# A change to a kernel

A Trainium2 kernel in raw Bass. Each change is traced through the code before it is run; then its result is given, and at the end why.

## The inputs

From the reference program:

~~~python
kernel_name = 'mk_seq_postln_d1_jaxref_r8_65c86a'
~~~

The reference program's inputs, by name, type and shape:

~~~text
L0_attn_hidden_states: float32 [2, 512, 512]
L0_attn_in_proj_w: float32 [18560, 512]
L0_attn_conv_w: float32 [10240, 1, 4]
L0_attn_conv_b: float32 [10240]
L0_attn_dt_bias: float32 [128]
L0_attn_D: float32 [128]
L0_attn_norm_w: float32 [8192]
L0_attn_out_proj_w: float32 [512, 8192]
L0_ffn_W_gate: float32 [1376, 512]
L0_ffn_W_up: float32 [1376, 512]
L0_ffn_W_down: float32 [512, 1376]
~~~

## The kernel

This version passes the check below. Parts that the changes do not touch are left out, as marked.

~~~python
from contextlib import ExitStack
import numpy as np
import concourse.bass as bass
from concourse import mybir
F32 = mybir.dt.float32
F32R = mybir.dt.float32r
ALU = mybir.AluOpType
ACT = mybir.ActivationFunctionType
P = 128
B, S, DM = 2, 512, 512
TOK = B * S
NCH = TOK // P
CPB = S // P
G, HG, HD = 8, 16, 64
NH = G * HG
GC = HG * HD
XT = GC // P
CT = XT + 2
KT = DM // P
TAPS = 4
FF = 1376
FT = -(-FF // P)
FR = FF - (FT - 1) * P
EPS = 1e-5
DT_MIN, DT_MAX = 0.001, 100.0
NCONST = 3
NSTAT = 5
S_DT, S_CS, S_ECS, S_DEC, S_CD = range(NSTAT)
HALO = 4
SPU = 2
TU = SPU * P
NU = NCH // SPU
JPS = CT // SPU
PIECE = KT * P
NPIECE = CT + XT
NST = 3
PRE = NPIECE
PASSES = ((0, 0), (0, 1), (1, 0))
assert CT % SPU == 0 and NPIECE % NST == 0
def build(nc, hid_t, hid_rows, w_pieces, w_dt, conv_wb, dt_bias, d_skip, norm_w,
          w_out, ffn_gate, ffn_up, ffn_down, neg_heads, identity, tri, last_row, out, cs_rows, stat_rows, sums):
    with ExitStack() as ctx:
        def sb(name, shape, dtype=F32):
            return ctx.enter_context(nc.sbuf_tensor(name, shape, dtype))
        def sb_shared(*specs):
            tensors = []
            for name, shape, dtype in specs[:-1]:
                with nc.sbuf_tensor(name, shape, dtype) as t:
                    tensors.append(t)
            return tensors + [sb(*specs[-1])]
        def ps(name, n):
            return ctx.enter_context(nc.psum_tensor(name, [P, n], F32))
        def sem(name):
            return ctx.enter_context(nc.semaphore(name))
# ... lines 55 to 64 left out
        acc = sb("acc", [P, DM])
        stat_flat = wo_flat[:, 0:G * NSTAT * NCH * HG]
        stat = stat_flat.rearrange("p (g q c h) -> p g q c h", g=G, q=NSTAT, c=NCH)
        gst = sb("gst", [P, NSTAT, NCH, HG])
        gnw = sb("gnw", [P, XT])
        dskip = sb("dskip", [P, NH])
        gdsk = sb("gdsk", [P, HG])
        ident = sb("ident", [P, P])
        triu = sb("triu", [P, P])
        E = sb("E", [P, 2, HG // 2, P])
        xT = sb("xT", [P, HG, HD])
        xdt = sb("xdt", [P, HG, HD])
        xds = sb("xds", [P, HG, HD])
        y = sb("y", [P, HG, HD])
        sg, yT_lo = sb_shared(("sg", [P, GC], F32), ("yT_lo", [P, XT, P], F32R))
        yT = sb("yT", [P, XT, P], F32R)
        prev = sb("prev", [P, HG, HD])
        bT = sb("bT", [P, P])
        cbm = sb("cbm", [P, P])
        cacc = sb("cacc", [P, 2, TU])
        ssq = sb("ssq", [P, 2])
        rstd = sb("rstd", [P, 2])
        ln_rstd = sb("ln_rstd", [P, CPB])
        expo = sb("expo", [P, 1])
        eps = sb("eps", [P, 1])
        bst = cbm[:, 0:CPB * 6].rearrange("p (c x) -> p c x", c=CPB)
        bag = sb("bag", [P, CPB, 2])
        cpar = sb("cpar", [P, 2, CT, TAPS + 1])
        ring = [ps("ring0", 512), ps("ring1", 512)]
        pT = ps("pT", 2 * 512)
        pS = ps("pS", 2 * 512)
        pY = ps("pY", 2 * 512)
        par_in = sem("par_in")
        const_in = sem("const_in")
        w_dt_in = sem("w_dt_in")
        hid_in = [sem("hid_in0"), sem("hid_in1")]
        cs_stored = sem("cs_stored")
        stage_in = [sem(f"stage_in{i}") for i in range(NST)]
        w_hi = sem("w_hi")
        w_split = sem("w_split")
        hid_split = sem("hid_split")
        hid_lo = sem("hid_lo")
        stat_stored = [sem("stat_stored0"), sem("stat_stored1")]
        gst_in = sem("gst_in")
        wo_in = sem("wo_in")
        acc_in = sem("acc_in")
        acc_stored = sem("acc_stored")
        rows_in = [sem("rows_in0"), sem("rows_in1")]
        e_in = [sem(f"e_in{h}") for h in range(2)]
        ffd_in = sem("ffd_in")
        out_stored = sem("out_stored")
        pre_pe = sem("pre_pe")
        pre_act = sem("pre_act")
        pre_dve = sem("pre_dve")
        conv_mm = sem("conv_mm")
        conv_tap0 = sem("conv_tap0")
        conv_step = sem("conv_step")
        conv_out = sem("conv_out")
        gate_mm = sem("gate_mm")
        gate_out = sem("gate_out")
        xt_mm = sem("xt_mm")
        cb_mm = sem("cb_mm")
        yoff_mm = sem("yoff_mm")
        st_mm = sem("st_mm")
        yd_mm = sem("yd_mm")
        yt_mm = sem("yt_mm")
        out_mm = sem("out_mm")
        xt_out = sem("xt_out")
        cb_out = sem("cb_out")
        bt_out = sem("bt_out")
        seg_done = sem("seg_done")
        exp_done = sem("exp_done")
        score_done = sem("score_done")
        yoff_used = sem("yoff_used")
        y_off = sem("y_off")
        y_diag = sem("y_diag")
        y_done = sem("y_done")
        sq_done = sem("sq_done")
        yt_out = sem("yt_out")
        yt_lo = sem("yt_lo")
        acc_done = sem("acc_done")
        st_dec = sem("st_dec")
        st_done = sem("st_done")
        xdt_done = sem("xdt_done")
        xds_done = sem("xds_done")
        xd_done = sem("xd_done")
        gdsk_done = sem("gdsk_done")
        cpar_in = [sem("cpar_in0"), sem("cpar_in1")]
        gnw_in = sem("gnw_in")
        wo_hi = sem("wo_hi")
        wo_lo = sem("wo_lo")
        rs_step = sem("rs_step")
        rs_done = sem("rs_done")
        pool_const = sem("pool_const")
        f_mm = sem("f_mm")
        f_act = sem("f_act")
        f_dve = sem("f_dve")
        f_t = sem("f_t")
        f_tc = sem("f_tc")
        f_lo = sem("f_lo")
        f_down = sem("f_down")
        f_bn = sem("f_bn")
        f_rs = sem("f_rs")
        f_rst = sem("f_rst")
        f_ln = sem("f_ln")
        f_res = sem("f_res")
        def heads(col):
            return col.unsqueeze(2).broadcast_to((P, HG, HD))
        w_dt_raw = prev[:, 0:8, :].rearrange("p a b -> p (a b)").rearrange("p (k h) -> p k h", k=KT)
        z = y[:, :, :].rearrange("p h d -> p (h d)")
        dt = E[:, 1, :, :].rearrange("p j l -> p (j l)")
        csf = xds[:, :, :].rearrange("p h d -> p (h d)")
        ez, ez1, ln_ez1 = [wo_flat[:, 2 * XT * DM - (i + 1) * GC:2 * XT * DM - i * GC] for i in range(3)]
        assert KT * TOK <= 2 * XT * DM - 3 * GC and G * NSTAT * NCH * HG <= 2 * XT * DM - 3 * GC
        def hview(t):
            return t[:, 0:GC].rearrange("p (h d) -> p h d", h=HG)
        def ring_users(s, fronts=True):
            c = [("c", s, (s % SPU) * JPS + i) for i in range(JPS)]
            g = [("g", s, h) for h in range(2)]
            if s == 0:
                parts = [c[:2], c[2:3], [c[3], g[0], c[4], g[1]]]
            elif s % CPB == 0:
                parts = [c[:2], c[2:3], [g[0], c[3], g[1], c[4]]]
            elif s < NCH - 1:
                parts = [c[:2], [], [c[2], g[0], c[3], g[1], c[4]]]
            else:
                parts = [c[:2], [], [g[0], c[2], g[1], c[3], c[4]]]
            return parts if fronts else [[x for x in p if x[0] == "g"] for p in parts]
        def follows(g, s):
            return s > 0 or not (isinstance(g, int) and g == 0)
        assert JPS == 5
        def spaced(s, users, pieces):
            k = 3 if s == NCH - 1 else 0
            order, left = list(users[:k]), pieces
            for x in users[k:]:
                order += left[:1] + [x]
                left = left[1:]
                if s == 0 and x[0] != "c" or x == ("c", 0, CT // SPU - 1):
                    done = sum(y[0] == "w" for y in order)
                    order += [("w", 0, t) for t in range(done, min(done + XT // 4, XT))]
            if s == 0:
                order += [("w", 0, t) for t in range(sum(y[0] == "w" for y in order), XT)]
            return order + left
        def cjob(g, s, t):
            return g * (NU * CT) + (CT * (1 + s // SPU) + t + 1)
        def cpar_count(g, u):
            assert NU % 2 == 0
            return g * (16 * NU // 2) + 16 * (u // 2 + 1)
        def piece(g, i):
            return g * NPIECE + (PRE + i + 1)
        ring_seq = [x for s in range(NCH) for part in ring_users(s) for x in part]
        NR = len(ring_seq)
        assert NR % 2 == 0
        ring_at = {k: i for i, k in enumerate(ring_seq)}
        def split_dst(i):
            if i < CT:
                return [wc[:, x, :, i * P:(i + 1) * P] for x in range(2)]
            return [wg[:, x, :, (i - CT) * P:(i - CT + 1) * P] for x in range(2)]
# ... lines 223 to 227 left out
        def pieces_in(g, s, last):
            if s == 0:
                return [(g - 1, i) for i in pieces_of_slot[0]]
            return [(g, i) for i in pieces_of_slot[s]]
        FF0 = PRE + (G - 1) * NPIECE
        FFP = pieces_of_slot[NCH - 1][-1] + 1
        NFP = 2 * B * FT
        LN_SETS = [tuple(range(b * CPB, (b + 1) * CPB)) for b in range(B)] + [(c,) for c in range(NCH)]
        LN_BEFORE = [sum(len(x) for x in LN_SETS[:i]) for i in range(len(LN_SETS))]
        sil = xds[:, :, :].rearrange("p h d -> p (h d)")
        NX = 2 * CT * TU // DM
        row_tiles = list(range(NX // 2)) + list(range(NX - (NCH - NX // 2), NX))
        rows = [xbuf[:, i * DM:(i + 1) * DM] for i in row_tiles]
        EARLY_ROWS = NX // 2
# ... lines 242 to 244 left out
        def ff_rows(t):
            return P if t < FT - 1 else FR
        def x1_after(i):
            return [CPB + 2 * (i - 2), CPB + 2 * (i - 2) + 1] if 2 <= i < 2 + CPB // 2 else []
        def ffd(t):
            return down_tiles[t][0:ff_rows(t), :]
        def hT(t):
            return wo_room[0:ff_rows(t), t // XT, t % XT, :]
        assert S == DM == 4 * P and len(down_tiles) >= FT and EARLY_ROWS > CPB
        block = ctx.enter_context(nc.Block())
        @block.sync
        def _(sp):
            sp.dma_start(hid_raw[:, 0:2, :], hid_t[:, 0:2, :]).then_inc(hid_in[0], 16)
            sp.dma_start(w_dt_raw, w_dt).then_inc(w_dt_in, 16)
            sp.dma_start(hid_raw[:, 2:4, :], hid_t[:, 2:4, :]).then_inc(hid_in[1], 16)
            sp.dma_start(xT[:, 0:2, :].rearrange("p a b -> p (a b)"),
                         dt_bias.broadcast_to((P, NH))).then_inc(par_in, 16)
            sp.dma_start(xdt[:, 0:2, :].rearrange("p a b -> p (a b)"),
                         neg_heads.broadcast_to((P, NH))).then_inc(par_in, 16)
            sp.dma_start(dskip[:, :], d_skip.broadcast_to((P, NH))).then_inc(par_in, 16)
            def load_piece(g, i, count):
                at = (PRE + i) % NST
                sp.wait_ge(w_split, count)
                sp.dma_start(stage[:, at, :, :], w_pieces[bass.ds(g, 1), i].rearrange("o p k c -> (o p) k c")
                             ).then_inc(stage_in[at], 16)
            for i in range(2):
                load_piece(0, i, 0)
            sp.dma_start(triu[:, :], tri).then_inc(const_in, 16)
            sp.dma_start(bT[:, :], last_row).then_inc(const_in, 16)
            sp.dma_start(ident[:, :], identity).then_inc(const_in, 16)
            def load_cpar(g, u):
                sp.dma_start(cpar[:, u % 2, :, :].rearrange("p t k -> p (t k)"),
                             conv_wb[bass.ds(g, 1)].rearrange("o p t k -> (o p) (t k)")).then_inc(cpar_in[u % 2], 16)
            load_cpar(0, 0)
            load_cpar(0, 1)
            for i in range(2, CT):
                load_piece(0, i, max(0, i + 1 - NST))
            sp.dma_start(acc[:, :], hid_rows[:, 0, :]).then_inc(acc_in, 16)
            sp.wait_ge(pre_act, 4)
            for g in range(G):
                sp.dma_start(cs_rows[g].rearrange("c j l -> j c l"), E[g * HG:(g + 1) * HG, 0, :, :]
                             ).then_inc(cs_stored, 16)
            for i in range(CT, CT + 2):
                load_piece(0, i, i + 1 - NST)
            sp.wait_ge(pre_act, 7)
            stat_dst, stat_src = stat_rows.rearrange("g p n -> p g n"), stat_flat.rearrange("p (g n) -> p g n", g=G)
            sp.dma_start(stat_dst[:, 0:1, :], stat_src[:, 0:1, :]).then_inc(stat_stored[0], 16)
            def spread(g, s):
                for h in range(2):
                    src = cs_rows[bass.ds(g, 1), s, h * (HG // 2):(h + 1) * (HG // 2), :]
                    src = src.rearrange("o j l -> o (j l)").broadcast_to((P, HG // 2 * P))
                    sp.dma_start(E[:, h, :, :].rearrange("p j l -> p (j l)"), src).then_inc(e_in[h], 16)
            def load_ff_piece(i):
                t = (i // 2) % FT
                r = ff_rows(t)
                at = (PRE + i) % NST
                sp.wait_ge(w_split, FF0 + i + 1 - NST)
                src = (ffn_gate, ffn_up)[i % 2]
                sp.dma_start(stage[:, at, :, 0:r], src[:, :, t * P:t * P + r]).then_inc(stage_in[at], 16)
            def load_gst(g):
                if not (isinstance(g, int) and g == 0):
                    sp.wait_ge(wo_lo, g)
                sp.dma_start(gnw[:, :], norm_w[bass.ds(g, 1)].rearrange("o p t -> (o p) t")).then_inc(gnw_in, 16)
                sp.wait_ge(xds_done, g * NCH)
                sp.wait_ge(st_done, g * NCH)
                sp.dma_start(gst[:, :, :, :].rearrange("p q c h -> p (q c h)"),
                             stat_rows[bass.ds(g, 1)].rearrange("o p n -> (o p) n")).then_inc(gst_in, 16)
            sp.wait_ge(cs_stored, 16 * G)
            spread(0, 0)
            sp.wait_ge(stat_stored[0], 16)
            load_gst(0)
            for i in range(CT + 2, pieces_of_slot[0][2]):
                load_piece(0, i, i + 1 - NST)
            sp.dma_start(stat_dst[:, 1:G, :], stat_src[:, 1:G, :]).then_inc(stat_stored[1], 16)
            def group(g, last):
                for s in range(NCH):
                    if s:
                        sp.wait_ge(yd_mm, g * NCH + s)
                        spread(g, s)
                    u = s // SPU + 2
                    if s % SPU == 0 and not (last and u >= NU):
                        sp.wait_ge(conv_out, g * (NU * CT) + (u - 1) * CT)
                        load_cpar(g + u // NU, u % NU)
                    if last and s == NCH - 2:
                        for c in range(EARLY_ROWS):
                            sp.dma_start(rows[c], sums[:, c, :]).then_inc(rows_in[0], 16)
                    for g1, i in pieces_in(g, s, last)[0 if s else 2:]:
                        if last and s:
                            load_ff_piece(i)
                        else:
                            load_piece(g1 + 1, i, piece(g1, i - NST))
                    if s == 0:
                        if follows(g, s):
                            sp.wait_ge(out_mm, g * NCH)
                        else:
                            sp.wait_ge(stat_stored[1], 16)
                        sp.dma_start(wo_raw, w_out[bass.ds(g, 1)].rearrange("o p k c -> (o p) k c")
                                     ).then_inc(wo_in, 16)
                    if follows(g, s):
                        sp.wait_ge(acc_done, g * NCH + s)
                        sp.dma_start(sums[:, (s - 1) % NCH, :], acc[:, :]).then_inc(acc_stored, 16)
                        sp.wait_ge(acc_stored, g * (16 * NCH) + 16 * s)
                        src = hid_rows if isinstance(g, int) and g == 0 else sums
                        sp.dma_start(acc[:, :], src[:, s, :]).then_inc(acc_in, 16)
                if not last:
                    for i in pieces_of_slot[0][:2]:
                        load_piece(g + 1, i, piece(g, i - NST))
                    load_gst(g + 1)
                    sp.wait_ge(yd_mm, g * NCH + NCH)
                    spread(g + 1, 0)
            group(0, False)
            with sp.Fori(1, G - 1) as g:
                group(g, False)
            group(G - 1, True)
            for i in range(FFP, FFP + 2):
                load_ff_piece(i)
# ... lines 361 to 375 left out
        def _(pool):
            pool.memset(expo[:, :], -0.5).then_inc(pool_const, 1)
            pool.memset(eps[:, :], EPS).then_inc(pool_const, 1)
            pool.wait_ge(pool_const, 2)
            def split_lo(dst, at, count, r=P):
                pool.wait_ge(w_hi, count)
                pool.tensor_tensor(dst[1], stage[:, at, :, 0:r], dst[0].bitcast(F32), ALU.subtract
                                   ).then_inc(w_split, 1)
            def lo_of(g, i):
                split_lo(split_dst(i), (PRE + i) % NST, piece(g, i))
            def rs(n_plus_1, s):
                k = s % 2
                pool.wait_ge(sq_done, n_plus_1)
                pool.tensor_tensor(rstd[:, k:k + 1], ssq[:, k:k + 1], eps[:, :], ALU.add
                                   ).then_inc(rs_step, 1)
                pool.wait_ge(rs_step, n_plus_1)
                pool.tensor_tensor(rstd[:, k:k + 1], rstd[:, k:k + 1], expo[:, :], ALU.pow
                                   ).then_inc(rs_done, 1)
            def ln_rs(i):
                k = len(LN_SETS[i])
                pool.wait_ge(f_bn, 2 * (LN_BEFORE[i] + k))
                pool.tensor_tensor(ln_rstd[:, 0:k].unsqueeze(2), bag[:, 0:k, 1:2],
                                   eps[:, :].unsqueeze(1).broadcast_to((P, k, 1)), ALU.add).then_inc(f_rst, 1)
                pool.wait_ge(f_rst, i + 1)
                pool.tensor_tensor(ln_rstd[:, 0:k], ln_rstd[:, 0:k], expo[:, :].broadcast_to((P, k)), ALU.pow
                                   ).then_inc(f_rs, 1)
# ... lines 402 to 404 left out
            def group(g, last):
                pool.wait_ge(xd_done, g * NCH)
                pool.tensor_copy(gdsk[:, :], dskip[:, bass.ds(g * HG, HG)]).then_inc(gdsk_done, 1)
                pool.wait_ge(gdsk_done, g + 1)
                pool.wait_ge(gst_in, g * 16 + 16)
                for s in range(NCH):
                    n = g * NCH + s
                    pieces = pieces_in(g, s, last)
                    if s == 0 and pieces:
                        lo_of(*pieces[0])
                    pool.wait_ge(xt_out, n + 1)
                    pool.wait_ge(yd_mm, n)
                    pool.tensor_tensor(xdt[:, :, :], xT[:, :, :], heads(gst[:, S_DT, s, :]), ALU.mult
                                       ).then_inc(xdt_done, 1)
                    pool.wait_ge(xdt_done, n + 1)
                    pool.wait_ge(st_mm, n)
                    pool.tensor_tensor(xds[:, :, :], xdt[:, :, :], heads(gst[:, S_DEC, s, :]), ALU.mult
                                       ).then_inc(xds_done, 1)
                    pool.tensor_tensor(xT[:, :, :], xT[:, :, :], heads(gdsk[:, :]), ALU.mult
                                       ).then_inc(xd_done, 1)
                    if follows(g, s):
                        rs(n, (s - 1) % NCH)
                    if s % CPB:
                        pool.wait_ge(st_done, n)
                        pool.wait_ge(yoff_mm, g * (NCH - 2) + s - s // CPB)
                        pool.tensor_tensor(prev[:, :, :], prev[:, :, :], heads(gst[:, S_CD, s, :]), ALU.mult
                                           ).then_inc(st_dec, 1)
                    if last and s == NCH - 1:
                        ln_rs(0)
                    for x in pieces[1 if s == 0 else 0:]:
                        lo_of(*x)
            group(0, False)
            with pool.Fori(1, G - 1) as g:
                group(g, False)
            group(G - 1, True)
            def ff_split(i):
                r = ff_rows((i // 2) % FT)
                split_lo([d[:, :, 0:r] for d in split_dst(i % NPIECE)], (PRE + i) % NST, FF0 + i + 1, r)
# ... lines 443 to 456 left out
        def _(act):
            def split_hi(dst, at, count, r=P):
                act.wait_ge(stage_in[at], 16 * count)
                act.activation(dst[0], stage[:, at, :, 0:r], ACT.Copy).then_inc(w_hi, 1)
            for h in range(2):
# ... lines 462 to 464 left out
            def tap0(job, t, ub, k):
                act.wait_ge(conv_mm, job)
                if not isinstance(job, int) or job > 2:
                    act.wait_ge(conv_out, job - 2)
                act.activation(cacc[:, t % 2, :], ring[k % 2][:, HALO:HALO + TU], ACT.Identity,
                               scale=cpar[:, ub, t, TAPS - 1:TAPS], bias=cpar[:, ub, t, TAPS:TAPS + 1]
                               ).then_inc(conv_tap0, 1)
            def silu_conv(job, t, ub):
                act.wait_ge(conv_step, 3 * job)
                act.activation(xc[:, ub, t, :], cacc[:, t % 2, :], ACT.Silu).then_inc(conv_out, 1)
            def split_hi_of(g, i):
                if i < CT:
                    act.wait_ge(conv_mm, cjob(g, NCH - 2 * SPU, i))
                else:
                    act.wait_ge(gate_mm, g * (2 * NCH) + 2 * NCH)
                k = PRE + i
                split_hi(split_dst(i), k % NST, g * (NPIECE // NST) + (k // NST + 1))
            def scale_wo(g, t):
                act.wait_ge(wo_in, g * 16 + 16)
                act.wait_ge(gnw_in, g * 16 + 16)
                act.activation(wo[:, 0, t, :], wo_raw[:, t, :], ACT.Identity, scale=gnw[:, t:t + 1]
                               ).then_inc(wo_hi, 1)
            def ring_out(g, s, users, between=None):
                ub, pending = (s // SPU + 1) % 2, None
                for x in users + [None]:
# ... lines 490 to 494 left out
                    if x and x[0] == "c":
                        tap0(cjob(g, s, x[2]), x[2], ub, ring_at[x])
                    elif x and x[0] == "g":
                        gate(g * NCH + s, s, x[2])
                    elif x and x[0] == "p":
                        split_hi_of(x[1], x[2])
                    elif x:
                        scale_wo(g, x[2])
                    if pending is not None:
                        silu_conv(cjob(g, s, pending), pending, ub)
                    pending = x[2] if x and x[0] == "c" else None
            def pre_pieces(a, b):
                for i in range(a, b):
                    split_hi(split_dst(i), i % NST, i // NST + 1)
            pre_pieces(0, 3)
            act.wait_ge(pre_dve, 1)
            act.activation(sg[:, :], z, ACT.Abs).then_inc(pre_act, 1)
            act.wait_ge(pre_act, 1)
            act.activation(ez, sg[:, :], ACT.Exp, scale=-1.0).then_inc(pre_act, 1)
            act.wait_ge(cpar_in[0], 16)
            tap0(1, 0, 0, 0)
            pre_pieces(3, 4)
            act.wait_ge(pre_dve, 2)
            act.activation(ln_ez1, ez1, ACT.Ln).then_inc(pre_act, 1)
            tap0(2, 1, 0, 1)
            silu_conv(1, 0, 0)
            pre_pieces(4, 6)
            tap0(3, 2, 0, 2)
            silu_conv(2, 1, 0)
            pre_pieces(6, 7)
            act.wait_ge(pre_pe, 4)
            act.activation(E[:, 0, :, :].rearrange("p j l -> p (j l)"), pY[:, :], ACT.Copy
                           ).then_inc(pre_act, 1)
            tap0(4, 3, 0, 3)
            silu_conv(3, 2, 0)
            pre_pieces(7, 9)
            dview = [stat[:, :, q, :, :] for q in range(NSTAT)]
            act.wait_ge(pre_dve, 11)
            act.activation(dview[S_ECS], dview[S_CS], ACT.Exp).then_inc(pre_act, 1)
            act.activation(dview[S_CD], dview[S_CD], ACT.Exp).then_inc(pre_act, 1)
            act.activation(dview[S_DEC], dview[S_DEC], ACT.Exp).then_inc(pre_act, 1)
            pre_pieces(9, CT)
            for t in range(4, CT):
                tap0(t + 1, t, 0, t)
                silu_conv(t, t - 1, 0)
                if t == CT - 2:
                    pre_pieces(CT, CT + 2)
            pre_pieces(CT + 2, pieces_of_slot[0][0])
            silu_conv(CT, CT - 1, 0)
            def y_transposed_out(n):
                act.wait_ge(yt_mm, n)
                act.wait_ge(out_mm, n - 1)
                act.activation(yT[:, :, :].rearrange("p a b -> p (a b)"), pT[:, :], ACT.Copy
                               ).then_inc(yt_out, 1)
            def y_square(n, s):
                act.wait_ge(yt_mm, n)
                act.activation(y[:, :, :].rearrange("p h d -> p (h d)"),
                               y[:, :, :].rearrange("p h d -> p (h d)"), ACT.Square,
                               scale=GC ** -0.5, accum_out=ssq[:, s % 2:s % 2 + 1]).then_inc(sq_done, 1)
            def gate(n, s, h):
                act.wait_ge(y_done, n)
                act.wait_ge(out_mm, n)
                act.wait_ge(gate_mm, n * 2 + h + 1)
                act.activation(sg[:, h * 512:(h + 1) * 512], ring[ring_at["g", s, h] % 2][:, :],
                               ACT.Silu).then_inc(gate_out, 1)
            def group(g, last):
                for s in range(NCH):
                    n = g * NCH + s
                    fronts = not (last and s >= NCH - SPU)
                    first, early, mid = ring_users(s, fronts)
                    act.wait_ge(xt_mm, n + 1)
                    act.wait_ge(y_off, n)
                    act.activation(xT[:, :, :].rearrange("p h d -> p (h d)"), pT[:, :], ACT.Copy
                                   ).then_inc(xt_out, 1)
                    if s % SPU == 0 and first:
                        act.wait_ge(cpar_in[(s // SPU + 1) % 2], cpar_count(g, s // SPU + 1))
                    pieces = [("p",) + x for x in pieces_in(g, s, last)]
                    if s == 0:
                        first, early, pieces = pieces[:1] + first, early + pieces[1:], []
                    ring_out(g, s, first, (lambda: y_transposed_out(n)) if follows(g, s) else None)
                    if follows(g, s):
                        y_square(n, (s - 1) % NCH)
                    ring_out(g, s, early)
                    for h in range(2):
                        act.wait_ge(seg_done, n * 2 + h + 1)
                        act.activation(E[:, h, :, :], E[:, h, :, :], ACT.Exp).then_inc(exp_done, 1)
                    ring_out(g, s, spaced(s, mid, pieces))
            group(0, False)
            with act.Fori(1, G - 1) as g:
                group(g, False)
            group(G - 1, True)
            def ff_split(i):
                r = ff_rows((i // 2) % FT)
                if i >= NPIECE:
                    act.wait_ge(f_mm, i - NPIECE + 1)
                k = FF0 + i
                split_hi([d[:, :, 0:r] for d in split_dst(i % NPIECE)], k % NST, k // NST + 1, r)
            def x1_hi(c):
                act.wait_ge(f_t, c + 1)
                act.activation(hid[:, 0, :, c * P:(c + 1) * P],
                               ring[c % 2][:, :].rearrange("p (k t) -> p k t", k=KT), ACT.Copy).then_inc(f_tc, 1)
# ... lines 596 to 616 left out
        def _(dve):
# ... lines 618 to 621 left out
            row = lambda t: t[:, 0:2, :].rearrange("p a b -> p (a b)").unsqueeze(1).broadcast_to((P, NCH, NH))
            def taps(job, t, ub, k, first):
                for d in range(1, TAPS):
                    if d == 1:
                        dve.wait_ge(conv_tap0, job)
                    else:
                        dve.wait_ge(conv_step, (job - 1) * 3 + (d - 1))
                    lo = d if first else 0
                    o = cacc[:, t % 2, lo:TU]
                    dve.scalar_tensor_tensor(out=o, in0=ring[k % 2][:, HALO - d + lo:HALO - d + TU],
                                             scalar=cpar[:, ub, t, TAPS - 1 - d:TAPS - d], in1=o,
                                             op0=ALU.mult, op1=ALU.add).then_inc(conv_step, 1)
            dve.wait_ge(par_in, 16 * NCONST)
            dve.wait_ge(pre_pe, 1)
            dve.tensor_tensor(z.rearrange("p (c h) -> p c h", c=NCH),
                              pS[:, :].rearrange("p (c h) -> p c h", c=NCH), row(xT), ALU.add
                              ).then_inc(pre_dve, 1)
            dve.wait_ge(cpar_in[0], 16)
            dve.wait_ge(pre_act, 2)
            dve.tensor_scalar(ez1, ez, 1.0, None, ALU.add).then_inc(pre_dve, 1)
            dve.wait_ge(pre_dve, 2)
            dve.tensor_scalar(dt, ez1, -1.0, 1e-30, ALU.add, ALU.max).then_inc(pre_dve, 1)
            dve.wait_ge(pre_dve, 3)
            dve.reciprocal(dt, dt).then_inc(pre_dve, 1)
            dve.wait_ge(pre_dve, 4)
            dve.tensor_tensor(dt, dt, ez, ALU.mult).then_inc(pre_dve, 1)
            dve.wait_ge(pre_dve, 5)
            dve.wait_ge(pre_act, 3)
            dve.tensor_tensor(dt, dt, ln_ez1, ALU.mult).then_inc(pre_dve, 1)
            dve.wait_ge(pre_dve, 6)
            dve.scalar_tensor_tensor(out=dt, in0=z, scalar=0.0, in1=dt, op0=ALU.max, op1=ALU.add
                                     ).then_inc(pre_dve, 1)
            dve.wait_ge(pre_dve, 7)
            dve.tensor_scalar(dt, dt, DT_MIN, DT_MAX, ALU.max, ALU.min).then_inc(pre_dve, 1)
            dve.wait_ge(pre_dve, 8)
            dve.tensor_tensor(ez.rearrange("p (c h) -> p c h", c=NCH), dt.rearrange("p (c h) -> p c h", c=NCH),
                              row(xdt), ALU.mult).then_inc(pre_dve, 1)
            taps(1, 0, 0, 0, True)
            taps(2, 1, 0, 1, True)
            dve.wait_ge(pre_pe, 2)
            dve.tensor_copy(csf, pS[:, :]).then_inc(pre_dve, 1)
            taps(3, 2, 0, 2, True)
            dve.wait_ge(pre_dve, 10)
            dve.wait_ge(pre_pe, 3)
            for g in range(G):
                def part(t):
                    return t.rearrange("p (c g h) -> p g c h", c=NCH, g=G)[:, g]
                dve.tensor_copy(stat[:, g, S_DT, :, :], part(dt))
                dve.tensor_copy(stat[:, g, S_CS, :, :], part(csf))
                dve.tensor_copy(stat[:, g, S_CD, :, :], part(pT[:, :]))
                k = dve.tensor_tensor(stat[:, g, S_DEC, :, :], part(pT[:, :]), part(csf), ALU.subtract)
                if g == G - 1:
                    k.then_inc(pre_dve, 1)
            def front(g, s, users):
                u = s // SPU + 1
                for t in [x[2] for x in users if x[0] == "c"]:
                    taps(cjob(g, s, t), t, u % 2, ring_at["c", s, t], u * TU % S == 0)
            for t in range(3, CT):
                taps(t + 1, t, 0, t, True)
            def finish_y(n, s):
                yv = y[:, :, :]
                dve.wait_ge(yd_mm, n)
                dve.wait_ge(y_off, n)
                dve.tensor_tensor(yv, hview(pY), yv, ALU.add).then_inc(y_diag, 1)
                dve.wait_ge(y_diag, n)
                dve.wait_ge(gate_out, n * 2)
                dve.tensor_tensor(yv, yv, sg[:, :].rearrange("p (h d) -> p h d", h=HG), ALU.mult
                                  ).then_inc(y_done, 1)
            def add_out(n, s, into=None):
                dve.wait_ge(out_mm, n)
                dve.wait_ge(rs_done, n)
                dve.wait_ge(acc_in, n * 16)
                dve.scalar_tensor_tensor(out=acc[:, :] if into is None else into, in0=pY[:, 0:DM],
                                         scalar=rstd[:, s % 2:s % 2 + 1], in1=acc[:, :],
                                         op0=ALU.mult, op1=ALU.add).then_inc(acc_done, 1)
            def y_low(n):
                dve.wait_ge(yt_out, n)
                dve.tensor_tensor(yT_lo[:, :, :], pT[:, :].rearrange("p (k t) -> p k t", k=XT),
                                  yT[:, :, :].bitcast(F32), ALU.subtract).then_inc(yt_lo, 1)
            dve.wait_ge(pre_act, 7)
            def group(g, last):
                for s in range(NCH):
                    n = g * NCH + s
                    fronts = not (last and s >= NCH - SPU)
                    first, early, mid = ring_users(s, fronts)
                    if follows(g, s):
                        finish_y(n, (s - 1) % NCH)
                    if s % SPU == 0 and fronts:
                        dve.wait_ge(cpar_in[(s // SPU + 1) % 2], cpar_count(g, s // SPU + 1))
                    dve.wait_ge(cb_mm, n + 1)
                    dve.wait_ge(score_done, n * 2)
                    dve.tensor_tensor(cbm[:, :], pS[:, 0:P], triu[:, :], ALU.mult).then_inc(cb_out, 1)
                    dve.tensor_copy(bT[:, :], pS[:, P:2 * P]).then_inc(bt_out, 1)
                    front(g, s, first)
                    if s == 0:
                        dve.wait_ge(gst_in, g * 16 + 16)
                    for h in range(2):
                        if h:
                            front(g, s, early)
                        dve.wait_ge(e_in[h], g * (16 * NCH) + 16 * (s + 1))
                        for j in range(HG // 2):
                            jj = h * (HG // 2) + j
                            ev = E[:, h, j, :]
                            k = dve.tensor_scalar(ev, ev, gst[:, S_CS, s, jj:jj + 1], 0.0,
                                                  ALU.subtract, ALU.min)
                        k.then_inc(seg_done, 1)
                        if h == 0 and follows(g, s):
                            y_low(n)
                    if s % CPB:
                        yv = y[:, :, :]
                        dve.wait_ge(yoff_mm, g * (NCH - 2) + s - s // CPB)
                        dve.wait_ge(yt_mm, n)
                        dve.wait_ge(sq_done, n)
                        dve.tensor_tensor(yv, hview(pS), heads(gst[:, S_ECS, s, :]), ALU.mult
                                          ).then_inc(yoff_used, 1)
                        dve.wait_ge(yoff_used, g * (NCH - 2) + s - s // CPB)
# ... lines 738 to 747 left out
                    nd = g * (NCH - 2) + s - s // CPB
                    k = 1 if mid[:1] and mid[0][0] == "c" else 2
                    front(g, s, mid[:k])
                    if s % CPB:
                        dve.wait_ge(st_dec, nd)
                        dve.wait_ge(st_mm, n + 1)
                        dve.tensor_tensor(prev[:, :, :], prev[:, :, :], hview(pS), ALU.add
                                          ).then_inc(st_done, 1)
                    else:
                        dve.wait_ge(st_mm, n + 1)
                        dve.tensor_copy(prev[:, :, :], hview(pS)).then_inc(st_done, 1)
# ... lines 759 to 775 left out
            with dve.Fori(1, G - 1) as g:
                group(g, False)
            group(G - 1, True)
            def x1_lo(c):
                dve.wait_ge(f_tc, c + 1)
                dve.tensor_tensor(hid[:, 1, :, c * P:(c + 1) * P],
                                  ring[c % 2][:, :].rearrange("p (k t) -> p k t", k=KT),
                                  hid[:, 0, :, c * P:(c + 1) * P].bitcast(F32), ALU.subtract).then_inc(f_lo, 1)
            def layernorms(i):
                chunks, before = LN_SETS[i], LN_BEFORE[i]
                dve.wait_ge(f_ln, before)
                for j, c in enumerate(chunks):
                    dve.bn_stats(bst[:, j, :], rows[c]).then_inc(f_bn, 1)
                for j, c in enumerate(chunks):
                    dve.wait_ge(f_bn, 2 * before + len(chunks) + j)
                    dve.bn_aggr(bag[:, j, :], bst[:, j, :]).then_inc(f_bn, 1)
                dve.wait_ge(f_rs, i + 1)
                for j, c in enumerate(chunks):
                    dve.tensor_scalar(rows[c], rows[c], bag[:, j, 0:1], ln_rstd[:, j:j + 1],
                                      ALU.subtract, ALU.mult).then_inc(f_ln, 1)
# ... lines 796 to 827 left out
        def _(pe):
# ... lines 829 to 835 left out
            mm.then_inc(pre_pe, 1)
            passes = [(k, a, b) for k in range(KT) for a, b in PASSES]
            def conv_job(t, k, u):
                t0 = u * TU
                lead = HALO if t0 % S else 0
                for i, (c, a, b) in enumerate(passes):
                    mm = pe.matmul(ring[k % 2][:, HALO - lead:HALO + TU], wc[:, a, c, t * P:(t + 1) * P],
                                   hid[:, b, c, t0 - lead:t0 + TU],
                                   start=(i == 0), stop=(i == len(passes) - 1))
                mm.then_inc(conv_mm, 1)
            def first_front(t):
                pe.wait_ge(w_split, t + 1)
                if t >= 2:
                    pe.wait_ge(conv_step, 3 * (t - 1))
                conv_job(t, t, 0)
            pe.wait_ge(hid_lo, 2)
            for t in range(2):
                first_front(t)
            pe.wait_ge(const_in, 16 * NCONST)
            pe.wait_ge(pre_dve, 9)
            for c in range(2):
                mm = pe.matmul(pS[:, c * 512:(c + 1) * 512], triu[:, :], ez[:, c * 512:(c + 1) * 512],
                               start=True, stop=True)
            mm.then_inc(pre_pe, 1)
            first_front(2)
            pe.wait_ge(pre_dve, 10)
            for c in range(2):
                mm = pe.matmul(pT[:, c * 512:(c + 1) * 512], bT[:, :], csf[:, c * 512:(c + 1) * 512],
                               start=True, stop=True)
            mm.then_inc(pre_pe, 1)
            for c in range(NCH):
                mm = pe.transpose(pY[:, c * P:(c + 1) * P], csf[:, c * P:(c + 1) * P], ident[:, :])
            mm.then_inc(pre_pe, 1)
            for t in range(3, CT):
                first_front(t)
            pe.wait_ge(pre_act, 4)
            pe.wait_ge(pre_dve, 11)
            def ring_free(g, i):
                if i >= 2:
                    kind, s, t = ring_seq[i - 2]
                else:
                    kind, s, t = ring_seq[i - 2 + NR]
                    assert kind == "c"
                    pe.wait_ge(conv_step, (g * (NU * CT) + (t + 1)) * 3)
                    return
                if kind == "c":
                    pe.wait_ge(conv_step, cjob(g, s, t) * 3)
                else:
                    pe.wait_ge(gate_out, g * (2 * NCH) + (2 * s + t + 1))
            def y_transposed(n, s):
                pe.wait_ge(y_done, n)
                pe.wait_ge(xt_out, n)
                for t in range(XT):
                    mm = pe.transpose(pT[:, t * P:(t + 1) * P],
                                      y[:, 2 * t:2 * t + 2, :].rearrange("p a b -> p (a b)"),
                                      ident[:, :])
                mm.then_inc(yt_mm, 1)
            def project(n, s):
                pe.wait_ge(yt_out, n)
                for t in range(XT):
                    for x in range(2):
                        pe.matmul(pY[:, 0:DM], yT[:, t, :], wo[:, x, t, :], start=(t == 0 and x == 0), stop=False)
                pe.wait_ge(yt_lo, n)
                for t in range(XT):
                    mm = pe.matmul(pY[:, 0:DM], yT_lo[:, t, :], wo[:, 0, t, :], start=False, stop=(t == XT - 1))
                mm.then_inc(out_mm, 1)
            def gate(g, n, s, h, fronts):
                if s == 0:
                    pe.wait_ge(w_split, piece(g - 1, NPIECE - 1))
                i = ring_at["g", s, h]
                if not fronts:
                    pe.wait_ge(gate_out, 2 * n + h)
                    pe.wait_ge(conv_step, 3 * cjob(g, NCH - SPU - 1, CT - 1))
                else:
                    ring_free(g, i)
                for m, (k, a, b) in enumerate(passes):
# ... lines 912 to 915 left out
            def ring_jobs(g, s, users, fronts):
                for kind, _, t in users:
                    if kind == "g":
                        gate(g, g * NCH + s, s, t, fronts)
                        continue
                    if s >= NCH - SPU:
                        pe.wait_ge(w_split, piece(g, t))
                    i = ring_at["c", s, t]
                    ring_free(g, i)
                    conv_job(t, i, (s // SPU + 1) % NU)
            def group(g, last):
                for s in range(NCH):
                    n = g * NCH + s
                    ub, q = s // SPU % 2, s % CPB
                    nd = g * (NCH - 2) + s - s // CPB
                    fronts = not (last and s >= NCH - SPU)
                    first, early, mid = ring_users(s, fronts)
                    tok = slice((s % SPU) * P, (s % SPU + 1) * P)
                    if s % SPU == 0:
                        pe.wait_ge(conv_out, g * (NU * CT) + CT * (1 + s // SPU))
                    if follows(g, s):
                        pe.wait_ge(yt_lo, n - 1)
                    for t in range(XT):
                        mm = pe.transpose(pT[:, t * P:(t + 1) * P], xc[:, ub, t, tok], ident[:, :])
                    mm.then_inc(xt_mm, 1)
                    pe.wait_ge(st_done, n)
                    pe.matmul(pS[:, 0:P], xc[:, ub, XT, tok], xc[:, ub, XT + 1, tok], start=True, stop=True)
                    pe.transpose(pS[:, P:2 * P], xc[:, ub, XT, tok], ident[:, :]).then_inc(cb_mm, 1)
                    ring_jobs(g, s, first, fronts)
                    if follows(g, s):
                        pe.wait_ge(xt_out, n + 1)
                        y_transposed(n, (s - 1) % NCH)
                    ring_jobs(g, s, early, fronts)
                    pe.wait_ge(bt_out, n + 1)
                    if q:
                        pe.wait_ge(cb_out, n + 1)
                        for h in range(2):
                            mm = pe.matmul(pS[:, h * 512:(h + 1) * 512], xc[:, ub, XT + 1, tok],
                                           prev[:, h * 8:h * 8 + 8, :].rearrange("p a b -> p (a b)"),
                                           start=True, stop=True)
                        mm.then_inc(yoff_mm, 1)
                    if s == 1:
                        pe.wait_ge(wo_lo, g + 1)
                    if follows(g, s):
                        project(n, (s - 1) % NCH)
                    pe.wait_ge(xds_done, n + 1)
                    pe.wait_ge(cb_out, n + 1)
                    if q:
                        pe.wait_ge(yoff_used, nd)
                    for h in range(2):
                        mm = pe.matmul(pS[:, h * 512:(h + 1) * 512], bT[:, :],
                                       xds[:, h * 8:h * 8 + 8, :].rearrange("p a b -> p (a b)"),
                                       start=True, stop=True)
                    mm.then_inc(st_mm, 1)
                    ring_jobs(g, s, mid, fronts)
                    pe.wait_ge(acc_done, n)
                    pe.wait_ge(score_done, n * 2 + 2)
                    pe.wait_ge(xdt_done, n + 1)
                    for j in range(HG):
                        mm = pe.matmul(pY[:, j * HD:(j + 1) * HD], E[:, j // 8, j % 8, :],
                                       xdt[:, j, :], start=True, stop=True)
                    mm.then_inc(yd_mm, 1)
            group(0, False)
            with pe.Fori(1, G - 1) as g:
                group(g, False)
            group(G - 1, True)
            def x1_transposed(c):
                pe.wait_ge(f_ln, c + 1)
                if c >= 2:
                    pe.wait_ge(f_lo, c - 1)
                for k in range(KT):
                    mm = pe.transpose(ring[c % 2][:, k * P:(k + 1) * P], rows[c][:, k * P:(k + 1) * P], ident[:, :])
                mm.then_inc(f_t, 1)
# ... lines 989 to 1026 left out
def kernel(L0_attn_hidden_states, L0_attn_in_proj_w, L0_attn_conv_w, L0_attn_conv_b, L0_attn_dt_bias,
# ... lines 1028 to 1034 left out
    def split_k(w):
        return w.T.reshape(KT, P, w.shape[0]).transpose(1, 0, 2)
    def by_group(a):
        xs = a[:inter].reshape((G, XT, P) + a.shape[1:])
        bs = a[inter:inter + G * P].reshape((G, 1, P) + a.shape[1:])
        cs = a[inter + G * P:].reshape((G, 1, P) + a.shape[1:])
        return np.concatenate([xs, bs, cs], axis=1)
# ... lines 1042 to 1066 left out
    args = [nc.dram_tensor(k, v.shape, F32, kind="ExternalInput").ap() for k, v in arrays.items()]
    out = nc.dram_tensor("out", [TOK, DM], F32, kind="ExternalOutput").ap()
    cs_rows = nc.dram_tensor("cs_rows", [G, NCH, HG, P], F32, kind="Internal").ap()
    stat_rows = nc.dram_tensor("stat_rows", [G, P, NSTAT * NCH * HG], F32, kind="Internal").ap()
    sums = nc.dram_tensor("sums", [P, NCH, DM], F32, kind="Internal").ap()
# ... lines 1072 to 1075 left out
~~~

## The check

Each version is built for the chip and then run in the instruction-level simulator with its race detector on. The run must end, and the outputs must be finite and agree with the reference within bounds. A version can fail by a data race, a semaphore race, a deadlock, NaN or inf, wrong values, a read of memory that it has not written, or a refusal by the build. The simulator fills memory that was never written with NaN and refuses most reads of bytes that still belong to an earlier tile.

## Change 1, to the kernel above

~~~diff
--- before.py
+++ after.py
@@ -98,7 +98,7 @@
         const_in = sem("const_in")
         w_dt_in = sem("w_dt_in")
         hid_in = [sem("hid_in0"), sem("hid_in1")]
-        cs_stored = sem("cs_stored")
+        cs_stored = [sem("cs_stored0"), sem("cs_stored1")]
         stage_in = [sem(f"stage_in{i}") for i in range(NST)]
         w_hi = sem("w_hi")
         w_split = sem("w_split")
@@ -172,7 +172,7 @@
             return col.unsqueeze(2).broadcast_to((P, HG, HD))
         w_dt_raw = prev[:, 0:8, :].rearrange("p a b -> p (a b)").rearrange("p (k h) -> p k h", k=KT)
         z = y[:, :, :].rearrange("p h d -> p (h d)")
-        dt = E[:, 1, :, :].rearrange("p j l -> p (j l)")
+        dt = sg[:, :]
         csf = xds[:, :, :].rearrange("p h d -> p (h d)")
         ez, ez1, ln_ez1 = [wo_flat[:, 2 * XT * DM - (i + 1) * GC:2 * XT * DM - i * GC] for i in range(3)]
         assert KT * TOK <= 2 * XT * DM - 3 * GC and G * NSTAT * NCH * HG <= 2 * XT * DM - 3 * GC
@@ -283,7 +283,7 @@
             sp.wait_ge(pre_act, 4)
             for g in range(G):
                 sp.dma_start(cs_rows[g].rearrange("c j l -> j c l"), E[g * HG:(g + 1) * HG, 0, :, :]
-                             ).then_inc(cs_stored, 16)
+                             ).then_inc(cs_stored[min(g, 1)], 16)
             for i in range(CT, CT + 2):
                 load_piece(0, i, i + 1 - NST)
             sp.wait_ge(pre_act, 7)
@@ -309,12 +309,14 @@
                 sp.wait_ge(st_done, g * NCH)
                 sp.dma_start(gst[:, :, :, :].rearrange("p q c h -> p (q c h)"),
                              stat_rows[bass.ds(g, 1)].rearrange("o p n -> (o p) n")).then_inc(gst_in, 16)
-            sp.wait_ge(cs_stored, 16 * G)
+            for x in range(2):
+                sp.wait_ge(cs_stored[x], 16 * (G - 1 if x else 1))
             spread(0, 0)
             sp.wait_ge(stat_stored[0], 16)
             load_gst(0)
             for i in range(CT + 2, pieces_of_slot[0][2]):
                 load_piece(0, i, i + 1 - NST)
+            sp.wait_ge(pre_act, 10)
             sp.dma_start(stat_dst[:, 1:G, :], stat_src[:, 1:G, :]).then_inc(stat_stored[1], 16)
             def group(g, last):
                 for s in range(NCH):
@@ -528,15 +530,18 @@
             tap0(4, 3, 0, 3)
             silu_conv(3, 2, 0)
             pre_pieces(7, 9)
-            dview = [stat[:, :, q, :, :] for q in range(NSTAT)]
-            act.wait_ge(pre_dve, 11)
-            act.activation(dview[S_ECS], dview[S_CS], ACT.Exp).then_inc(pre_act, 1)
-            act.activation(dview[S_CD], dview[S_CD], ACT.Exp).then_inc(pre_act, 1)
-            act.activation(dview[S_DEC], dview[S_DEC], ACT.Exp).then_inc(pre_act, 1)
+            def stat_exp(a, b, count):
+                act.wait_ge(pre_dve, count)
+                for q_to, q_from in ((S_ECS, S_CS), (S_CD, S_CD), (S_DEC, S_DEC)):
+                    act.activation(stat[:, a:b, q_to, :, :], stat[:, a:b, q_from, :, :], ACT.Exp
+                                   ).then_inc(pre_act, 1)
+            stat_exp(0, 1, 11)
             pre_pieces(9, CT)
             for t in range(4, CT):
                 tap0(t + 1, t, 0, t)
                 silu_conv(t, t - 1, 0)
+                if t == CT - 3:
+                    stat_exp(1, G, 12)
                 if t == CT - 2:
                     pre_pieces(CT, CT + 2)
             pre_pieces(CT + 2, pieces_of_slot[0][0])
@@ -660,24 +665,27 @@
             taps(2, 1, 0, 1, True)
             dve.wait_ge(pre_pe, 2)
             dve.tensor_copy(csf, pS[:, :]).then_inc(pre_dve, 1)
-            taps(3, 2, 0, 2, True)
             dve.wait_ge(pre_dve, 10)
             dve.wait_ge(pre_pe, 3)
-            for g in range(G):
+            def stat_of(g):
                 def part(t):
                     return t.rearrange("p (c g h) -> p g c h", c=NCH, g=G)[:, g]
                 dve.tensor_copy(stat[:, g, S_DT, :, :], part(dt))
                 dve.tensor_copy(stat[:, g, S_CS, :, :], part(csf))
                 dve.tensor_copy(stat[:, g, S_CD, :, :], part(pT[:, :]))
                 k = dve.tensor_tensor(stat[:, g, S_DEC, :, :], part(pT[:, :]), part(csf), ALU.subtract)
-                if g == G - 1:
+                if g in (0, G - 1):
                     k.then_inc(pre_dve, 1)
+            stat_of(0)
+            taps(3, 2, 0, 2, True)
             def front(g, s, users):
                 u = s // SPU + 1
                 for t in [x[2] for x in users if x[0] == "c"]:
                     taps(cjob(g, s, t), t, u % 2, ring_at["c", s, t], u * TU % S == 0)
             for t in range(3, CT):
                 taps(t + 1, t, 0, t, True)
+                for g in range(2 * t - 5, min(2 * t - 3, G)):
+                    stat_of(g)
             def finish_y(n, s):
                 yv = y[:, :, :]
                 dve.wait_ge(yd_mm, n)
@@ -698,7 +706,6 @@
                 dve.wait_ge(yt_out, n)
                 dve.tensor_tensor(yT_lo[:, :, :], pT[:, :].rearrange("p (k t) -> p k t", k=XT),
                                   yT[:, :, :].bitcast(F32), ALU.subtract).then_inc(yt_lo, 1)
-            dve.wait_ge(pre_act, 7)
             def group(g, last):
                 for s in range(NCH):
                     n = g * NCH + s
@@ -869,7 +876,7 @@
             for t in range(3, CT):
                 first_front(t)
             pe.wait_ge(pre_act, 4)
-            pe.wait_ge(pre_dve, 11)
+            pe.wait_ge(pre_dve, 12)
             def ring_free(g, i):
                 if i >= 2:
                     kind, s, t = ring_seq[i - 2]
~~~

### Trace

**Step 1. The hunks in order.**
- `cs_stored` becomes two semaphores.
- `dt` moves from `E[:, 1]` to `sg`, whose bytes are shared with `yT_lo`.
- The first `cs_rows` store increments `cs_stored[0]`, and the other seven increment `cs_stored[1]`.
- SP waits 16 and 112 on them. It gains `wait_ge(pre_act, 10)` before the store of `stat` groups 1 to 7.
- ACT: the three Exps become `stat_exp(0, 1, 11)` and, at t == 7, `stat_exp(1, G, 12)`.
- DVE: the `stat` loop becomes `stat_of(g)`, with group 0 before `taps(3, ...)` and the rest between later taps.
- DVE loses `wait_ge(pre_act, 7)`.
- PE waits `pre_dve` 12 in place of 11.

**Step 2. Sizes and coverage.** XT = 8, CT = 10, NCH = 8, G = 8. `sg` is [P, 1024], and the half of `E` was 8*128 = 1024, so `part(dt)` with c=8, g=8, h=16 still fits. `range(2*t - 5, min(2*t - 3, 8))` gives 1,2 at t=3; 3,4 at t=4; 5,6 at t=5; 7 at t=6; and nothing for t=7 to 9. With `stat_of(0)`, every group is written exactly once.

**Step 3. pre_dve by hand.** z is 1, ez1 is 2, the five following `dt` writes are 3 to 7, the clip is 8, `ez` is 9, and `csf` is 10. `stat_of(0)` gives 11 and `stat_of(7)` gives 12. All increments come from one in-order queue. ACT's 11 and 12 therefore mean group 0 ready and all groups ready.

**Step 4. pre_act by hand.** Abs is 1, Exp 2, Ln 3, and the `E` copy 4. `stat_exp(0, 1, 11)` gives 5, 6, 7 and `stat_exp(1, G, 12)` gives 8, 9, 10. SP's 7 precedes the group 0 store, and its 10 precedes the store of groups 1 to 7. Each store thus follows its own Exps, and through ACT's waits the DVE copies too.

**Step 5. `dt` in `sg`: is Abs data still needed when `dt` is first written?** The Exp reads `sg` into `ez` and increments to 2. DVE has `dve.wait_ge(pre_act, 2)` before `ez1`, ahead of the first `dt` write, so that read is finished. The in-place chain keeps its `pre_dve` wait before every link. `stat_of(0)` reads `dt` behind `wait_ge(pre_dve, 10)`.

**Step 6. Who overwrites `sg` next?** `stat_of(7)` is the last reader of `dt`.
- ACT's `gate` writes `sg` after `gate_mm` reaches n*2+h+1. PE issues its first gate matmul only after `pe.wait_ge(pre_dve, 12)`, so the order runs DVE 12, PE, `gate_mm`, ACT.
- The other tenant, `yT_lo`, is first written in `y_low(1)`. It waits `yt_out` 1, which descends from PE's group work, also behind 12.

The Trainium skill's VectorE page warns only about reads after writes without a wait; this is an overwrite after a read, and it has semaphore order.

**Step 7. `csf` in `xds`, and `pT`.** These are now read until `stat_of(7)`, and SP releases `gst` earlier, at pre_act 7. Can Pool write `xds` too soon? Pool waits `xt_out` 1 before `xdt`, and `xdt_done` before `xds`. `xt_out` 1 needs `xt_mm` 1, whose transposes follow PE's wait for 12. Those same transposes are the next writers of `pT`, so neither its bytes nor its banks meet DVE's reads. While DVE reads `pT`, PE writes `pY` and the ring, which are other banks.

**Step 8. The `stat` region.** It spans 8*5*8*16 = 5120 floats. `ln_ez1`, `ez1` and `ez` begin at 8192 - 3072 = 5120, so they are disjoint. Group g occupies 640g to 640g+639. ACT's Exps and the first DMA touch group 0 while DVE writes 1 to 7, with no shared byte.

The placement of `hid_raw` is in left-out lines, but the assert with `KT * TOK` suggests it lies under `stat`. Does the earlier `stat_of(0)` overwrite it too soon? It waits `pre_pe` 3. PE had passed `hid_lo` 2 and pre_pe 1 before that, so the splits and the dt projection are over.

`wo_raw` still loads after `stat_stored[1]`, which now follows pre_act 10. `scale_wo` waits `wo_in`, so `wo` cannot replace `stat` while it is being stored.

**Step 9. The removed DVE wait.** What could DVE now reach before ACT's Exps end? `cbm` and `bT` are written after `cb_mm` 1. PE's read of `last_row` in `bT` ended at `pre_pe` 3, and `cb_mm` follows 12. `gst` is read after `gst_in` 16, which descends from pre_act 7 and `stat_stored[0]`. `E` is touched after `e_in`, which comes after pre_act 4 and the `cs_rows` stores. Nothing printed in DVE's early group code touches `stat` bytes; the `wo` low part follows `wo_in` through `wo_hi`.

**Step 10. `cs_stored` and `E`.** One store gives 16, and seven give 112. Both waits are full totals, the form the DMA page of the Trainium skill requires, since intermediate counts do not say which bytes landed. `spread(0, 0)` then overwrites `E[:, 0]` after all its reads. `E[:, 1]` now has no preamble tenant.

**Step 11. Deadlock along the new order.** DVE at `stat_of(0)` needs pre_pe 3. PE needs `w_split` 3, `conv_step` 3 for `first_front(2)`, then `pre_dve` 10. `conv_step` 3 is from `taps(1)`, already issued, and 10 precedes DVE's wait. `taps(3)` then needs `conv_tap0` 3; ACT issues it after pieces 4 and 5, without needing 11. ACT's pre_pe 4 follows 3 on PE.

`silu_conv(3, 2)` waits `conv_step` 9, from `taps(3)`, after `stat_of(0)`. At ACT t=7, `tap0(8, 7)` and `silu_conv(7, 6)` come first, needing conv_step 21. Wait 12 then comes from `stat_of(7)`, right after `taps(7, 6)`. DVE's next `taps(8, 7)` has its tap0 already issued.

SP's pre_act 10 sits after its preamble piece loads. Pieces 10 and 11 were loaded before pre_act 7, so ACT can split them at t=8. Piece 12 needs `w_split` 10, met through piece 9, split before the t loop. Later loads need splits ACT performs without `stat_stored[1]`. PE's 12 follows `first_front(9)`, which needs conv_step 24 from `taps(8)`, issued after `stat_of(7)`. No cycle appears.

**Step 12. DRAM and operands.** `load_gst(0)` reads `stat_rows[0]` after `stat_stored[0]`. `load_gst(1)` follows SP's `stat_stored[1]` wait in group 0, s == 0. Exps use SBUF operands with the same dims as before, and the `stat_of` bodies are unchanged.

**Step 13. Weighing.** Lines left out (aliases near `wo_flat`, parts of `group` and `kernel`) are not judged. The riskiest new access is the long life of `dt` in `sg` against ACT's gate output. It is closed by `pe.wait_ge(pre_dve, 12)`. No fault was found, so the forecast is that the check passes.

Verdict before the run: it passes the check (chance of passing: 92 in 100).

### Result

The version passed the check.

## Why change 1 passed

A near version failed with a data race:

~~~text
RaceCondition: Single-core race (core 0)
WRITE(E) without proper synchronization with prior op READ(E) which is DVE instruction #29, but this WRITE is only synchronized with DVE instructions through #25. The current op is SDMA packets on HWDGE queue of SP (qSPDynamicHW) engines 0,1,2,3,4,5,6,7,8,9,10,11,12,13,14,15 (#34 on engine 0).
Prior Instruction I-3322 : DVE TensorCopy out=[dt.float32@wo_room_set+640:[[8192, 128], [1, 128]]] in=[dt.float32@E_set+1040:[[2048, 128], [128, 8], [1, 16]]] 
[cut]
~~~

From that version to this one:

~~~diff
--- before.py
+++ after.py
@@ -173,5 +173,5 @@
         w_dt_raw = prev[:, 0:8, :].rearrange("p a b -> p (a b)").rearrange("p (k h) -> p k h", k=KT)
         z = y[:, :, :].rearrange("p h d -> p (h d)")
-        dt = E[:, 1, :, :].rearrange("p j l -> p (j l)")
+        dt = sg[:, :]
         csf = xds[:, :, :].rearrange("p h d -> p (h d)")
         ez, ez1, ln_ez1 = [wo_flat[:, 2 * XT * DM - (i + 1) * GC:2 * XT * DM - i * GC] for i in range(3)]
~~~

The easiest place to break is the lifetime of `dt`. Change 1 splits the `stat` work, so `dve.tensor_copy(stat[:, g, S_DT, :, :], part(dt))` for groups 1 to 7 now runs after `pre_dve` 11. The spreads into `E` can be issued earlier than those copies.

In the passing kernel `dt` was `E[:, 1]`. It was protected because SP waited `pre_act` 7 before `spread(0, 0)`, and counts 5 to 7 followed `pre_dve` 11, then reached only after all eight groups. After the change, 11 covers group 0 only.

The near version kept `dt` in `E`. Its message names a DVE TensorCopy from `E_set+1040` (1024 + 16, the group 1 columns of `E[:, 1]`) to `wo_room_set+640` (640 * 1, group 1's `S_DT`). The unordered write comes from SP's queue and is likely `spread(0, 0)` with h = 1.

`dt = sg[:, :]` removes that overlap. The next writers of `sg` are ACT's `gate` and DVE's `y_low`. Both depend on PE work behind `pe.wait_ge(pre_dve, 12)`, which only `stat_of(7)` completes.

The deciding rule, from the message and the code, is that a DMA write needs a semaphore path from every earlier reader of its bytes on another engine.

The trace in hindsight. The forecast was right. Steps 5 and 6 decided it, with step 10's remark that "`E[:, 1]` now has no preamble tenant". The trace did not spell out that SP's `pre_act` 7 no longer covers the reads of groups 1 to 7.

Step 12 is false in two phrases. "with the same dims as before": the Exps covered 8 groups and now cover 1 and 7. "the `stat_of` bodies are unchanged": the increment condition went from `g == G - 1` to `g in (0, G - 1)`.

Step 8 guessed the place of `hid_raw`, and step 9's remark on the `wo` low part rested on left-out lines. The pass does not show where `hid_raw` lies, but it shows that the simulator found no race over either and no deadlock of the kind step 11 looked for. Chip behaviour was not run.

To carry over. When one count that covered a whole loop is split so that its old value covers only the first part, list every buffer the later parts still read and check each next writer, DMAs included, against the new final count.
